# A change to a kernel

A Trainium2 kernel in raw Bass. Each change is traced through the code before it is run; then its result is given, and at the end why.

## The inputs

From the reference program:

~~~python
kernel_name = 'mk_gnn_ffn_d2_gnn_r32_84ba40'
~~~

The reference program's inputs, by name, type and shape:

~~~text
x: float32 [3125, 256]
src: int32 [50000]
dst: int32 [50000]
edge_attr_3: float32 [50000, 3]
edge_weight: float32 [50000]
L0_gnn_weight: float32 [256, 256]
L0_gnn_learnable_diag: float32 [256]
L0_gnn_bias: float32 [256]
L0_ffn_gate_w: float32 [256, 16]
L0_ffn_gate_b: float32 [16]
L0_ffn_w1: float32 [16, 256, 512]
L0_ffn_b1: float32 [16, 512]
L0_ffn_w2: float32 [16, 512, 256]
L0_ffn_b2: float32 [16, 256]
L0_ffn_gamma: float32 [256]
L0_ffn_beta: float32 [256]
L1_gnn_W: float32 [256, 256]
L1_gnn_a_src: float32 [8, 32]
L1_gnn_a_dst: float32 [8, 32]
L1_gnn_edge_W: float32 [256, 3]
L1_gnn_edge_b: float32 [256]
L1_gnn_bias: float32 [256]
L1_ffn_W1: float32 [256, 1024]
L1_ffn_b1: float32 [1024]
L1_ffn_Wg: float32 [1024, 8]
L1_ffn_bg: float32 [8]
L1_ffn_Wd: float32 [8, 1024, 256]
L1_ffn_bd: float32 [8, 256]
~~~

## The kernel

This version passes the check below. Parts that the changes do not touch are left out, as marked.

~~~python
import concourse.bass as bass
from concourse import mybir
from concourse.alu_op_type import AluOpType as ALU
from contextlib import ExitStack, contextmanager
F32 = mybir.dt.float32
I32 = mybir.dt.int32
BF16 = mybir.dt.bfloat16
ACT = mybir.ActivationFunctionType
AX = mybir.AxisListType.X
P = 128
N = 3125
C = 256
KC = C // P
NT = (N + P - 1) // P
# ... lines 15 to 20 left out
H, D = 8, 32
E0, F0 = 16, 512
E1, F1 = 8, 1024
FC0, FC1 = F0 // P, F1 // P
S0 = (2 * NPAD + E0 * (P - 1)) // P
S1 = (NPAD + E1 * (P - 1)) // P
# ... lines 27 to 36 left out
    def __init__(self, eng, sem):
        self.eng, self.sem, self.base, self.n = eng, sem, 0, 0
# ... lines 39 to 42 left out
    def turn(self, i, per):
        self.start, self.per = (self.base + self.n if not hasattr(self, "start") else self.start), per
        self.base, self.n = self.start + i * per, 0
# ... lines 46 to 49 left out
class Pool_:
    def __init__(self, nc, ctx, tag):
        self.nc, self.ctx, self.tag = nc, ctx, tag
    def sb(self, name, shape, dt=F32):
        return self.ctx.enter_context(self.nc.sbuf_tensor(f"{self.tag}_{name}", shape, dt))
    def ps(self, name, shape, dt=F32):
        return self.ctx.enter_context(self.nc.psum_tensor(f"{self.tag}_{name}", shape, dt))
    def sem(self, name):
        sem = self.nc.alloc_semaphore(f"{self.tag}_{name}")
        self.ctx.callback(spent.append, sem)
        return sem
spent = []
def reuse_semaphores(nc):
    nc.clear_and_free_semaphores(list(spent))
    spent.clear()
    nc.all_engine_barrier()
def bc(ap, at, n):
    shape = list(ap.shape)
    ap = ap.unsqueeze(at)
    return ap.broadcast_to(shape[:at] + [n] + shape[at:])
# ... lines 70 to 79 left out
    s_pool, s_chain = a.sem("pool"), a.sem("chain")
    with nc.Block() as block:
        @block.gpsimd
        def _(pool):
            nc.gpsimd.iota(cst["iota"][:], pattern=[[1, P]], base=0, channel_multiplier=0,
                           allow_small_or_imprecise_dtypes=True).then_inc(s_pool, 1)
            nc.gpsimd.iota(ip[:], pattern=[[0, 1]], base=0, channel_multiplier=1,
                           allow_small_or_imprecise_dtypes=True).then_inc(s_pool, 1)
        @block.vector
        def _(dve):
            link = Chain(dve, s_chain)
            dve.wait_ge(s_pool, 2)
            link(nc.vector.tensor_scalar(cst["lower"][:], cst["iota"][:], ip[:, 0:1], None, ALU.is_gt))
            link(nc.vector.tensor_scalar(cst["ident"][:], cst["iota"][:], ip[:, 0:1], None, ALU.is_equal))
            link(nc.vector.tensor_copy(cst["identb"][:], cst["ident"][:]))
            link(nc.vector.memset(cst["ones"][:], 1.0))
# ... lines 96 to 98 left out
    part = a.sb("part", [P, EJ], I32)
    nxt, falls, falls_ps = a.sb("nxt", [P, EJ], I32), a.sb("falls", [P, 1]), a.ps("falls_ps", [P, 512])
    s_in, s_chain, s_next, s_falls, s_sum, s_clear, s_dump = (
        a.sem(m) for m in ("in", "chain", "next", "falls", "sum", "clear", "dump"))
# ... lines 103 to 105 left out
        def _(pool):
            nc.gpsimd.memset(nxt[:], N).then_inc(s_clear, 1)
            nc.gpsimd.memset(x[:, NT - 1, :], 0.0).then_inc(s_clear, 1)
            nc.gpsimd.iota(dump[:].rearrange("p a q -> p (a q)"), pattern=[[P, 4 * G]], base=DUMP, channel_multiplier=1,
                           allow_small_or_imprecise_dtypes=True).then_inc(s_dump, 1)
            pool.wait_ge(s_dump, 1)
# ... lines 112 to 141 left out
        def _(pe):
            pe.wait_ge(s_falls, 1)
            nc.tensor.matmul(falls_ps[0:1, 0:1], cst["ones"][:EP, 0:1], falls[:EP], start=True, stop=True).then_inc(s_sum, 1)
def windows(link, V, cst, total_ps, w, bucket, starti, gb):
    K = NT
# ... lines 147 to 166 left out
def plan_edges(nc, a, A, cst, ek, rec1, tab1, mtab, mask, seen, buckets, starts, gbs, ewz):
    K = NT
    count, before = a.sb("count", [P, 2, K]), a.sb("before", [P, K])
# ... lines 170 to 172 left out
    first = a.sb("first", [P, K])
    fill, zero = a.sb("fill", [P, G, 8]), a.sb("zero", [P, G, RW])
    below_ps, total_ps = a.ps("below", [P, 512]), [a.ps(f"total{k}", [P, 512]) for k in range(2)]
    wn, enc, encb, rest = a.sb("wn", [P, KC, 3]), a.sb("enc", [4, C]), a.sb("encb", [4, 3, C], BF16), a.sb("rest", [4, C])
    turned = a.ps("turned", [P, 512])
    s_chain, s_count, s_sums, s_fill, s_tail, s_rec = (a.sem(m) for m in ("chain", "count", "sums", "fill", "tail", "rec"))
    s_wn, s_bias, s_turned, s_enc, s_zero, s_split, s_out = (
        a.sem(m) for m in ("wn", "bias", "turned", "enc", "zero", "split", "out"))
# ... lines 181 to 197 left out
        def _(pool):
            nc.gpsimd.memset(ewz[:], 0.0).then_inc(s_zero, 1)
            nc.gpsimd.memset(fill[:], 0.0).then_inc(s_fill, 1)
            pool.wait_ge(s_fill, 1)
            nc.gpsimd.memset(fill[:, :, 1], -1.0).then_inc(s_fill, 1)
            nc.gpsimd.memset(zero[:], 0.0).then_inc(s_fill, 1)
# ... lines 204 to 237 left out
                last = nc.tensor.transpose(turned[0:3, o * P:(o + 1) * P], wn[:, o, :], cst["ident"][:])
# ... lines 239 to 258 left out
    part, digit, pos = a.sb("part", [P, EJ], I32), a.sb("digit", [P, EJ]), a.sb("pos", [P, EJ], I32)
    before, count, total, base = (a.sb(m, [P, NT]) for m in ("before", "count", "total", "base"))
# ... lines 261 to 264 left out
    s_chain, s_count, s_sums, s_back, s_begin = (a.sem(m) for m in ("chain", "count", "sums", "back", "begin"))
# ... lines 266 to 307 left out
        def _(pe):
            with guarded(pe, only_if):
                for d, (shift, K) in enumerate(digits):
                    pe.wait_ge(s_count, d + 1)
                    nc.tensor.matmul(below_ps[:, 0:K], cst["lower"][:EP, :], count[:EP, 0:K], start=True, stop=True)
                    nc.tensor.matmul(total_ps[:, 0:K], cst["ones"][:EP, :], count[:EP, 0:K], start=True, stop=True).then_inc(s_sums, 1)
# ... lines 314 to 336 left out
def message_rows(nc, a, A, cst, n, tab1, starti, nbucket, gb, dump, mtab, etab, segtab, ix1, penn, wts, s_w1, s_wts):
    H8 = H
    RS, ES = 4, 8
# ... lines 340 to 358 left out
    s_store, s_segst = [a.sem(f"store{s}") for s in range(ES)], [a.sem(f"segst{s}") for s in range(2)]
    rows = sorted1[:].rearrange("p g (q r) -> p g q r", r=8)
# ... lines 361 to 363 left out
        at = groups(t)
        return sorted1[:, at[0]:at[-1] + 1, :].rearrange("p g (q r) -> p (g q) r", r=8)
    with nc.Block() as block:
# ... lines 367 to 535 left out
        def _(act):
            S = nc.scalar
# ... lines 538 to 602 left out
def message_sums(nc, a, cst, mtab, starti, nbucket, gb, agg, x, wts, s_wts):
    RS = 6
    rows = [a.sb(f"rows{s}", [P, G, RW]) for s in range(RS)]
    hot = [a.sb(f"hot{s}", [P, G, P]) for s in range(2)]
    low = [a.sb(f"low{s}", [P, G]) for s in range(2)]
    part = [a.ps(f"part{s}", [P, 512]) for s in range(2)]
    s_chain, s_hot, s_mm, s_took, s_bias = (a.sem(m) for m in ("chain", "hot", "mm", "took", "bias"))
# ... lines 610 to 612 left out
        def _(sp):
            for g in range(NG):
                at = sp.value_load(starti[0:1, g:g + 1], min_val=0, max_val=E)
                if g >= RS:
                    sp.wait_ge(s_mm, g - RS + 1)
                sp.dma_start(rows[g % RS][:].rearrange("p q r -> p (q r)"),
                             mtab[bass.ds(at, GE), :].rearrange("(p q) r -> p (q r)", p=P)).then_inc(s_rows[g % RS], 16)
        @block.gpsimd
        def _(pool):
            pool.wait_ge(s_wts, 16 * SMALL)
            nc.gpsimd.tensor_tensor(x[:], x[:], bc(wts["bi"][:], 1, NT), ALU.add).then_inc(s_bias, 1)
            pool.wait_ge(s_bias, 1)
# ... lines 625 to 634 left out
            def take(g):
                b = dve.value_load(gb[0:1, g:g + 1], min_val=0, max_val=NT - 1)
                to = agg[:, bass.ds(b, 1), :].rearrange("p a c -> p (a c)")
                dve.wait_ge(s_mm, g + 1)
                V.tensor_tensor(to, to, part[g % 2][:, 0:C], ALU.add).then_inc(s_took, 1)
                dve.wait_ge(s_took, g + 1)
# ... lines 641 to 657 left out
TB = 5
TURNS = NT // TB
HW = H * (D + 1)
HR = C + H
HN = C + H
HP = C + 2 * H
PF = 10
def layernorm(nc, tag, x, y, table=None, ready=None):
    def tile(of, i, b):
        return of[:, bass.ds(i * TB + b, 1), :].rearrange("p a c -> p (a c)")
    with ExitStack() as ctx:
# ... lines 669 to 671 left out
        s_stats, s_chain, s_var, s_std = a.sem("stats"), a.sem("chain"), a.sem("var"), a.sem("std")
        s_y, s_out = a.sem("y"), a.sem("out")
        with nc.Block() as block:
# ... lines 675 to 697 left out
            def _(act):
                act.wait_ge(s_var, 1)
                nc.scalar.activation(t0[:], var[:], ACT.Sqrt).then_inc(s_std, 1)
            @block.sync
            def _(sp):
                if table is not None:
                    sp.wait_ge(s_y, NT)
                    sp.dma_start(table.rearrange("(t p) c -> p t c", p=P), y[:]).then_inc(s_out, 16)
                    sp.wait_ge(s_out, 16)
def row_broadcast(sp, to, vec, sem):
    sp.dma_start(to, vec.unsqueeze(0).broadcast_to([P] + list(vec.shape))).then_inc(sem, 16)
SMALL = 9
def small_weights(sp, A, wts, sem):
    row_broadcast(sp, wts["dg"][:], A["L0_gnn_learnable_diag"], sem)
    row_broadcast(sp, wts["bi"][:], A["L0_gnn_bias"], sem)
    sp.dma_start(wts["w"][:], A["L0_gnn_weight"].rearrange("(k p) c -> p k c", p=P)).then_inc(sem, 16)
    sp.dma_start(wts["wg"][:], A["L0_ffn_gate_w"].rearrange("(k p) e -> p k e", p=P)).then_inc(sem, 16)
    row_broadcast(sp, wts["bg"][:], A["L0_ffn_gate_b"], sem)
    sp.dma_start(wts["b1"][0:E0 * FC0], A["L0_ffn_b1"].rearrange("e (f p) -> (e f) p", p=P)).then_inc(sem, 16)
    row_broadcast(sp, wts["ga"][:], A["L0_ffn_gamma"], sem)
# ... lines 718 to 731 stand in the diff
        link(V.tensor_tensor(var, st[:, :, 1], st[:, :, 4], ALU.subtract))
        link(V.tensor_tensor(var, var, var, ALU.mult))
        link(V.tensor_tensor(t0, st[:, :, 2], st[:, :, 5], ALU.add))
# ... lines 735 to 745 stand in the diff
        return V.tensor_scalar(to, row, self.mean[:, i:i + 1], self.t0[:, i:i + 1], ALU.subtract, ALU.mult)
def nodes0(nc, a, cst, wts, s_wts, x, n, agg, ntab, logits):
    two = range(2)
    xs, xt = [a.sb(f"xs{s}", [P, C]) for s in two], [a.sb(f"xt{s}", [P, C]) for s in two]
    nn, xg = [a.sb(f"nn{s}", [P, TB, C]) for s in two], [a.sb(f"xg{s}", [P, C]) for s in two]
    p_t, p_o, p_g = ([a.ps(f"{m}{s}", [P, 512]) for s in two] for m in ("p_t", "p_o", "p_g"))
    p_l, p_b = a.ps("p_l", [P, 512]), a.ps("p_b", [P, 512])
    norm = Norm(a, "norm")
    s_chain, s_dg, s_xs, s_t, s_xt, s_o, s_up, s_n, s_g, s_xg, s_l, s_took, s_b, s_b1 = (a.sem(m) for m in (
        "chain", "dg", "xs", "t", "xt", "o", "up", "n", "g", "xg", "l", "took", "b", "b1"))
    s_store = [a.sem(f"store{s}") for s in two]
    AHEAD, BEHIND = 2, 8
    with nc.Block() as block:
        @block.sync
        def _(sp):
            for c in range(TURNS):
                sp.wait_ge(s_n, (c + 1) * TB)
                sp.dma_start(ntab[c * TB * P:(c + 1) * TB * P].rearrange("(t p) c -> p t c", p=P),
                             nn[c % 2][:]).then_inc(s_store[c % 2], 16)
            for k in two:
                sp.wait_ge(s_store[k], 16 * ((TURNS - k + 1) // 2))
        @block.vector
        def _(dve):
# ... lines 769 to 779 left out
            def normalized(c):
                norm.scale(dve, link, V, c)
                if c >= 2:
                    dve.wait_ge(s_store[c % 2], 16 * (c // 2))
                    dve.wait_ge(s_g, (c - 1) * TB)
                for b in range(TB):
                    norm.apply(V, c * TB + b, nn[c % 2][:, b, :], x[:, c * TB + b, :]).then_inc(s_n, 1)
            def take(c):
                dve.wait_ge(s_l, (c + 1) * TB)
                V.tensor_tensor(logits[:, c * TB:(c + 1) * TB, :], p_l[:, 0:TB * E0].rearrange("p (t e) -> p t e", e=E0),
                                bc(wts["bg"][:], 1, TB), ALU.add).then_inc(s_took, 1)
# ... lines 791 to 809 left out
            def turn(i):
                pe.wait_ge(s_xs, i + 1)
                if i >= 2:
                    pe.wait_ge(s_xt, i - 1)
                for k in range(KC):
                    last = T.transpose(p_t[i % 2][:, k * P:(k + 1) * P], xs[i % 2][:, k * P:(k + 1) * P], cst["ident"][:])
                last.then_inc(s_t, 1)
# ... lines 817 to 854 left out
        def _(act):
            S = nc.scalar
            def copy_turned(i):
                act.wait_ge(s_t, i + 1)
                if i >= 2:
                    act.wait_ge(s_o, i - 1)
                S.copy(xt[i % 2][:], p_t[i % 2][:, 0:C]).then_inc(s_xt, 1)
# ... lines 862 to 880 left out
        top = [a.sb(f"top{r}", [P, NT]) for r in range(ranks)]
        eq, rev = a.sb("eq", [P, NT, K]), a.sb("rev", [P, K])
        s_chain, s_arg, s_exp = a.sem("chain"), a.sem("arg"), a.sem("exp")
# ... lines 884 to 910 left out
            def _(act):
                act.wait_ge(s_arg, 1)
                to = top[1] if ranks == 2 else logits
                nc.scalar.activation(to[:], to[:], ACT.Exp).then_inc(s_exp, 1)
def route(nc, a, cst, keys, ranks, K, S, experts, gather_at, scatter_at, first_load=None):
    J = ranks * NT
# ... lines 917 to 919 left out
    before, count, groups, ends, base = (a.sb(m, [P, K]) for m in ("before", "count", "groups", "ends", "base"))
    ti, posf, posi, part = a.sb("ti", [P, K], I32), a.sb("posf", [P, J]), a.sb("posi", [P, J], I32), a.sb("part", [P, J], I32)
# ... lines 922 to 924 left out
    JP = 5
    PARTS = J // JP
    hot, code = ([a.sb(f"{m}{s}", shape, BF16) for s in range(2)] for m, shape in (("hot", [P, JP, P]), ("code", [P, JP, 3, S])))
    at, late = a.sb("at", [P, S]), a.sb("late", [P, S])
    below_ps, total_ps, p_code = a.ps("below", [P, 512]), a.ps("total", [P, 512]), a.ps("p_code", [P, 512])
    s_pool, s_chain, s_count, s_sums, s_hot, s_code = (a.sem(m) for m in ("pool", "chain", "count", "sums", "hot", "code"))
    with nc.Block() as block:
        @block.gpsimd
        def _(pool):
            nc.gpsimd.iota(column[:], pattern=[[1, J]], base=0, channel_multiplier=0,
                           allow_small_or_imprecise_dtypes=True).then_inc(s_pool, 1)
            nc.gpsimd.iota(spare[:], pattern=[[P, S]], base=ranks * NPAD, channel_multiplier=1,
                           allow_small_or_imprecise_dtypes=True).then_inc(s_pool, 1)
        @block.sync
        def _(sp):
            if first_load is not None:
                first_load(sp)
# ... lines 942 to 1000 left out
def run_experts(nc, a, cst, tiles, count, experts, gather_at, scatter_at, rows_table, w1, b1t, FC, w2, b2, func, ytable,
                ready):
    RS = 3
    two, slots = range(2), range(RS)
    HB = (FC * P + 511) // 512
    rows, ys = [a.sb(f"rows{s}", [P, C]) for s in slots], [a.sb(f"ys{s}", [P, C]) for s in slots]
    xt, ht = [a.sb(f"xt{s}", [P, C]) for s in two], [a.sb(f"ht{s}", [P, FC, P]) for s in two]
    turned, y = [a.ps(f"turned{s}", [P, 512]) for s in two], [a.ps(f"y{s}", [P, 512]) for s in two]
    hidden = [a.ps(f"hidden{s}", [P, HB * 512]) for s in two]
    s_turned, s_xt, s_hidden, s_ht, s_y, s_ys, s_go = (
        a.sem(m) for m in ("turned", "xt", "hidden", "ht", "y", "ys", "go"))
    s_rows, s_out = ([a.sem(f"{m}{s}") for s in slots] for m in ("rows", "out"))
# ... lines 1013 to 1015 left out
    with nc.Block() as block:
        @block.gpsimd
        def _(pool):
            def gather(t):
                if t >= RS:
                    pool.wait_ge(s_turned, t - RS + 1)
                    pool.sem_inc(s_go, 1)
                nc.gpsimd.indirect_dma_start(
                    rows[t % RS][:], None, rows_table,
                    bass.IndirectOffsetOnAxis(ap=gather_at[:, t:t + 1], axis=0)).then_inc(s_rows[t % RS], 16)
            def scatter(t):
                pool.wait_ge(s_ys, t + 1)
                pool.sem_inc(s_go, 1)
                nc.gpsimd.indirect_dma_start(
                    ytable, bass.IndirectOffsetOnAxis(ap=scatter_at[:, t:t + 1], axis=0),
                    ys[t % RS][:], None).then_inc(s_out[t % RS], 16)
# ... lines 1032 to 1040 stand in the diff
        def _(dve):
            V = nc.vector
            def expert(t):
                return dve.value_load(experts[0:1, t:t + 1], min_val=0, max_val=count - 1)
            def bring(t, e):
                if t >= 2:
                    dve.wait_ge(s_hidden, t - 1)
                V.tensor_copy(own[t % 2][:], w1[:, bass.ds(e, 1)].rearrange("p a k f -> p (a k) f")).then_inc(s_own, 1)
            def emit(t, e):
                dve.wait_ge(s_y, t + 1)
                if t >= RS:
                    dve.wait_ge(s_out[t % RS], 16 * (t // RS))
# ... lines 1053 to 1067 left out
        def _(pe):
            T = nc.tensor
            def turn(t):
                pe.wait_ge(s_rows[t % RS], 16 * (t // RS + 1))
                if t >= 2:
                    pe.wait_ge(s_xt, t - 1)
                for k in range(KC):
                    last = T.transpose(turned[t % 2][:, k * P:(k + 1) * P], rows[t % RS][:, k * P:(k + 1) * P], cst["ident"][:])
                last.then_inc(s_turned, 1)
            def expert(t):
                return pe.value_load(experts[0:1, t:t + 1], min_val=0, max_val=count - 1)
            def first_products(t):
                of = w1 if fixed else own[t % 2]
# ... lines 1081 to 1090 left out
            def second_products(t, e):
                of = w2[:, bass.ds(e, 1)].rearrange("p a f c -> p (a f) c")
# ... lines 1093 to 1112 left out
        def _(act):
            S = nc.scalar
            def copy_rows(t):
                act.wait_ge(s_turned, t + 1)
                if t >= 2:
                    act.wait_ge(s_hidden, t - 1)
                S.copy(xt[t % 2][:], turned[t % 2][:, 0:C]).then_inc(s_xt, 1)
            def units(t):
                e = 0 if fixed else act.value_load(experts[0:1, t:t + 1], min_val=0, max_val=count - 1)
                act.wait_ge(s_hidden, t + 1)
                if t >= 2:
                    act.wait_ge(s_y, t - 1)
                for f in range(FC):
                    bias = b1t[:, 0, f:f + 1] if fixed else b1t[:, bass.ds(e, 1), f:f + 1].rearrange("p a b -> p (a b)")
                    last = S.activation(ht[t % 2][:, f, :], hidden[t % 2][:, f * P:(f + 1) * P], func, bias=bias)
                last.then_inc(s_ht, 1)
            copy_rows(0)
            copy_rows(1)
            for t in range(tiles):
# ... lines 1132 to 1160 stand in the diff
    rest = [a.sb(f"rest{s}", [P, HN]) for s in range(TB)]
    p_w = a.ps("p_w", [P, KC, C])
# ... lines 1163 to 1177 stand in the diff
                at = slice(c * TB * P, (c + 1) * TB * P)
                for r, of in enumerate((ytable[0:NPAD], ytable[NPAD:2 * NPAD], n_table)):
                    sp.dma_start(got[r][c % 2][:], of[at].rearrange("(t p) c -> p t c", p=P)).then_inc(s_got[c % 2], 16)
            def store(i):
                sp.wait_ge(s_row, i + 1)
                sp.dma_start(hdram[i * P:(i + 1) * P], row[i % 4][:, H:HP]).then_inc(s_out[i % 4], 16)
            load(0)
            load(1)
            sp.wait_ge(s_none, 1)
            sp.dma_start(hdram[ZROW:ZROW + 1], none[:]).then_inc(s_zero, 16)
# ... lines 1188 to 1195 left out
        def _(dve):
            link, V = Chain(dve, s_chain), nc.vector
            def combine(c):
                dve.wait_ge(s_got[c % 2], 48 * (c // 2 + 1))
                for b in range(TB):
                    i = c * TB + b
                    to = got[2][c % 2][:, b, :]
# ... lines 1203 to 1206 left out
            def update(c):
# ... lines 1208 to 1210 left out
                to = x[:, c * TB:(c + 1) * TB, :]
# ... lines 1212 to 1217 left out
            def normalized(c):
                again.scale(dve, link, V, c)
                if c >= 2:
                    dve.wait_ge(s_t, (c - 1) * TB)
                for b in range(TB):
                    again.apply(V, c * TB + b, n2[c % 2][:, b, :], x[:, c * TB + b, :]).then_inc(s_n, 1)
# ... lines 1224 to 1278 left out
        def _(act):
            S = nc.scalar
            def copy_turned(i):
                act.wait_ge(s_t, i + 1)
                if i >= 2:
                    act.wait_ge(s_o, i - 1)
                S.copy(xt[i % 2][:], p_t[i % 2][:, 0:C]).then_inc(s_xt, 1)
            def take(i):
# ... lines 1287 to 1296 left out
            def third(i):
# ... lines 1298 to 1304 left out
            for c in range(TURNS):
                if c + 2 < TURNS:
                    norm.root(act, S, c + 2)
                for i in range(c * TB, (c + 1) * TB):
                    copy_turned(i)
                    if i % TB:
                        take(i - 1)
                take((c + 1) * TB - 1)
                if c + 1 < TURNS:
                    again.root(act, S, c + 1)
                for i in range(c * TB, (c + 1) * TB):
                    second(i)
                for i in range(c * TB, (c + 1) * TB):
# ... lines 1318 to 1327 stand in the diff
        b = Pool_(nc, c1, "ffn0x")
        w2, b2b = b.sb("w2", [P, E0, FC0, C]), b.sb("b2b", [P, E0, C])
        experts, gather_at, scatter_at = b.sb("experts", [1, S0], I32), b.sb("gat", [P, S0], I32), b.sb("sat", [P, S0], I32)
        s_w2 = b.sem("w2")
        def load(sp):
            for e in range(E0):
                sp.dma_start(w2[:, e], A["L0_ffn_w2"][e].rearrange("(k p) c -> p k c", p=P)).then_inc(s_w2, 16)
            row_broadcast(sp, b2b[:], A["L0_ffn_b2"], s_w2)
        with ExitStack() as c2:
            keys = Pool_(nc, c2, "ffn0k").sb("keys", [P, 2 * NT])
            gate(nc, "gate0", cst, logits, E0, keys, [w[:] for w in wt])
            route(nc, Pool_(nc, c2, "route0"), cst, keys, 2, E0, S0, experts[:], gather_at[:], scatter_at[:], load)
        with ExitStack() as c2:
# ... lines 1341 to 1370 stand in the diff
    full = (NT - 1) * P
    with nc.Block() as block:
        @block.sync
        def _(sp):
            for c in range(TURNS):
                sp.dma_start(got[c][:], ytab[c * TB * P:(c + 1) * TB * P].rearrange("(t p) c -> p t c", p=P)).then_inc(s_got[c], 16)
            for c in range(TURNS):
                sp.wait_ge(s_x, (c + 1) * TB)
                lo, hi = c * TB, min((c + 1) * TB, NT - 1)
                sp.dma_start(out[lo * P:hi * P].rearrange("(t p) c -> p t c", p=P), x[:, lo:hi, :]).then_inc(s_out, 16)
            sp.dma_start(out[full:N], x[0:N - full, NT - 1, :]).then_inc(s_out, 16)
            sp.wait_ge(s_out, 16 * (TURNS + 1))
        @block.vector
        def _(dve):
            V = nc.vector
            for i in range(NT):
                c, b = i // TB, i % TB
# ... lines 1388 to 1470 stand in the diff
    link(V.tensor_copy(parts[1], rest))
    link(V.tensor_tensor(rest, rest, parts[1], ALU.subtract))
    link(V.tensor_copy(parts[2], rest))
def attention(nc, a, cst, etab, segtab, ewz, ix1, penn, gb, hparts, hdram, acc):
    RS, SE = 12, 10
    two = range(2)
    LAG = 7
    top = a.sb("top", [P, NT, H], BF16)
# ... lines 1479 to 1481 left out
    rows = a.sb("rows", [P, RS, G, HR])
    enc = [a.sb(f"enc{s}", [P, G, C]) for s in two]
    al = [a.sb(f"al{s}", [P, BC, H]) for s in two]
    run, rb, back = a.sb("run", [P, P]), a.sb("rb", [P, P]), a.sb("back", [P, P], BF16)
# ... lines 1486 to 1490 left out
    p_h = a.ps("p_h", [P, G, C])
# ... lines 1492 to 1500 left out
    s_rows, s_hz, s_seg = ([a.sem(f"{m}{s}") for s in range(k)] for m, k in (("rows", RS), ("hz", SE), ("seg", 2)))
# ... lines 1502 to 1507 left out
    with nc.Block() as block:
# ... lines 1509 to 1613 left out
        def _(act):
            S = nc.scalar
# ... lines 1616 to 1662 left out
        def _(dve):
# ... lines 1664 to 1717 left out
            def gathered(g, b):
                t, j = g // BG, g % BG
                to = acc[:, bass.ds(b, 1), :].rearrange("p a (h d) -> p (a h) d", d=D + 1)
# ... lines 1721 to 1728 left out
            for s in range(NG + LAG + 3):
# ... lines 1730 to 1736 left out
                if j == 1 and 0 < t <= NB:
                    maxima(t - 1, [held[g] for g in groups(t - 1)])
                if j == 2 and 0 < t <= NB:
                    differences(t - 1)
                if 0 <= s - LAG < NG:
                    messages(s - LAG)
                if 0 <= s - LAG - 1 < NG:
# ... lines 1744 to 1771 stand in the diff
        top = Pool_(nc, ctx, "top")
        cst = {n: top.sb(n, [P, P]) for n in ("iota", "lower", "ident", "ones")}
        cst["identb"], cst["ip"] = top.sb("identb", [P, P], BF16), top.sb("ip", [P, 1])
        with ExitStack() as c1:
            constants(nc, Pool_(nc, c1, "const"), cst)
        gb = [top.sb(f"gb{k}", [1, NG], I32) for k in range(2)]
        ix1, penn = top.sb("ix1", [P, NG, G], I32), top.sb("penn", [P, NG * G])
        ewz = top.sb("ewz", [P, G, C], BF16)
        s_x = top.sem("x_in")
        tab1 = nc.dram_tensor("tab1", (E + GE, 8), F32, kind="Internal").ap()
        mtab = nc.dram_tensor("mtab", (DUMP + 4 * GE, RW), F32, kind="Internal").ap()
        ntab = nc.dram_tensor("ntab", (NPAD, C), F32, kind="Internal").ap()
# ... lines 1784 to 1787 left out
        with ExitStack() as cx:
# ... lines 1789 to 1806 left out
            s_w1, s_wts = w.sem("w1"), w.sem("small")
            logits, wt = w.sb("logits", [P, NT, E0]), [w.sb(f"wt{r}", [P, NT]) for r in range(2)]
            with ExitStack() as ce:
                wts["w1"] = Pool_(nc, ce, "first").sb("w1", [P, E0, KC, F0])
                with ExitStack() as cn:
# ... lines 1812 to 1817 left out
                    with ExitStack() as c2:
                        message_rows(nc, Pool_(nc, c2, "msgs"), A, cst, n, tab1, starts[1], buckets[1], gb[1], dump, mtab,
                                     etab, segtab, ix1, penn, wts, s_w1, s_wts)
                    reuse_semaphores(nc)
                    with ExitStack() as c2:
                        agg = Pool_(nc, c2, "agg").sb("agg", [P, NT, C])
                        with ExitStack() as c3:
                            message_sums(nc, Pool_(nc, c3, "sums"), cst, mtab, starts[0], buckets[0], gb[0], agg, x, wts, s_wts)
# ... lines 1826 to 1844 stand in the diff
        'L1_ffn_W1', 'L1_ffn_b1', 'L1_ffn_Wg', 'L1_ffn_bg', 'L1_ffn_Wd', 'L1_ffn_bd']
_OUT = ((N, C), 'float32')
def kernel(**inputs):
    import numpy as np
    import concourse.bacc as bacc
    from concourse.bass_utils import run_bass_kernel_spmd
    nc = bacc.Bacc("TRN2", target_bir_lowering=False, num_devices=1)
# ... lines 1852 to 1860 left out
~~~

## The check

Each version is built for the chip and then run in the instruction-level simulator with its race detector on. The run must end, and the outputs must be finite and agree with the reference within bounds. A version can fail by a data race, a semaphore race, a deadlock, NaN or inf, wrong values, a read of memory that it has not written, or a refusal by the build. The simulator fills memory that was never written with NaN and refuses most reads of bytes that still belong to an earlier tile. The race detector takes semaphore waits and drains, with what follows from them, as order. Queue order serves between TensorE's matmuls and transposes, except in the row-tile case below; on another engine it does not order a compute instruction's write after an earlier compute instruction's read, whatever the distance. It also counts as data races, when nothing orders them, two engines on one PSUM bank and 32-partition quadrant, reads included; two matmuls from different row tiles of one tiling mode into one bank and quadrant; and two Pool instructions in which different Q7 cores both read or both write the same 16 partitions, the cores being counted from each operand's start partition. A wait on an engine's compute instruction covers its earlier compute instructions. Most reads of SBUF or PSUM bytes last written under another tensor's name are refused, padding included.

## Change 1, to the kernel above

~~~diff
--- before.py
+++ after.py
@@ -718,14 +718,17 @@
     row_broadcast(sp, wts["be"][:], A["L0_ffn_beta"], sem)
     sp.dma_start(wts["wn"][:], A["L1_gnn_W"].rearrange("(o p) c -> p o c", p=P)).then_inc(sem, 16)
 class Norm:
-    def __init__(self, a, tag):
+    def __init__(self, a, tag, per=None):
+        self.per = per or TB
         self.st = a.sb(f"{tag}_st", [P, NT, 6])
         self.mean, self.var, self.t0 = (a.sb(f"{tag}_{m}", [P, NT]) for m in ("mean", "var", "t0"))
         self.s_var, self.s_std = a.sem(f"{tag}_var"), a.sem(f"{tag}_std")
+    def of(self, c):
+        return slice(c * self.per, min(c * self.per + self.per, NT))
     def stats(self, link, V, i, row):
         link(V.bn_stats(self.st[:, i, :], row))
     def variance(self, link, V, c):
-        at = slice(c * TB, c * TB + TB)
+        at = self.of(c)
         st, mean, var, t0 = self.st[:, at], self.mean[:, at], self.var[:, at], self.t0[:, at]
         link(V.tensor_tensor(mean, st[:, :, 1], st[:, :, 4], ALU.add))
         link(V.tensor_scalar(mean, mean, 0.5, None, ALU.mult))
@@ -735,11 +738,11 @@
         link(V.tensor_scalar(t0, t0, 1.0 / C, EPS, ALU.mult, ALU.add))
         V.scalar_tensor_tensor(var, var, 0.25, t0, ALU.mult, ALU.add).then_inc(self.s_var, 1)
     def root(self, act, S, c):
-        at = slice(c * TB, c * TB + TB)
+        at = self.of(c)
         act.wait_ge(self.s_var, c + 1)
         S.activation(self.t0[:, at], self.var[:, at], ACT.Sqrt).then_inc(self.s_std, 1)
     def scale(self, dve, link, V, c):
-        at = slice(c * TB, c * TB + TB)
+        at = self.of(c)
         dve.wait_ge(self.s_std, c + 1)
         link(V.reciprocal(self.t0[:, at], self.t0[:, at]))
     def apply(self, V, i, to, row):
@@ -1032,9 +1035,9 @@
             for t in range(RS):
                 gather(t)
             for t in range(tiles):
-                scatter(t)
                 if t + RS < tiles:
                     gather(t + RS)
+                scatter(t)
             for s in slots:
                 pool.wait_ge(s_out[s], 16 * ((tiles - s + RS - 1) // RS))
         @block.vector
@@ -1132,29 +1135,11 @@
                 units(t)
                 if t + 2 < tiles:
                     copy_rows(t + 2)
-def load_biases(nc, a, cst, b1, b1t, b2, b2b):
-    rows = b1.shape[0] * b1.shape[1] // P
-    flat, turned = a.sb("flat", [rows, P]), a.ps("turned", [P, 512])
-    s_in, s_turned, s_done = a.sem("in"), a.sem("turned"), a.sem("done")
-    with nc.Block() as block:
-        @block.sync
-        def _(sp):
-            sp.dma_start(flat[:], b1.rearrange("e (f p) -> (e f) p", p=P)).then_inc(s_in, 16)
-            row_broadcast(sp, b2b[:], b2, s_done)
-            sp.wait_ge(s_done, 16)
-        @block.tensor
-        def _(pe):
-            pe.wait_ge(s_in, 16)
-            nc.tensor.transpose(turned[:, 0:rows], flat[:], cst["ident"][0:rows, 0:rows]).then_inc(s_turned, 1)
-        @block.scalar
-        def _(act):
-            act.wait_ge(s_turned, 1)
-            nc.scalar.copy(b1t[:].rearrange("p e f -> p (e f)"), turned[:, 0:rows]).then_inc(s_turned, 1)
 def nodes1(nc, a, cst, A, wts, s_wts, x, n_table, ytable, wt, hparts, hdram):
     two = range(2)
     got = [[a.sb(f"got{r}{s}", [P, TB, C]) for s in two] for r in range(3)]
     y, n2 = [a.sb(f"y{s}", [P, TB, C]) for s in two], [a.sb(f"n2{s}", [P, TB, C]) for s in two]
-    w, av = a.sb("w", [P, KC, HP]), a.sb("av", [P, 2, C])
+    w, av, bi = a.sb("w", [P, KC, HP]), a.sb("av", [P, 2, C]), a.sb("bi", [P, C])
     tmp, none = a.sb("tmp", [P, KC, C]), a.sb("none", [1, HR])
     xt = [a.sb(f"xt{s}", [P, C]) for s in two]
     row = [a.sb(f"row{s}", [P, HP]) for s in range(4)]
@@ -1163,15 +1148,16 @@
     p_t, p_o = ([a.ps(f"{m}{s}", [P, 512]) for s in two] for m in ("p_t", "p_o"))
     norm, again = Norm(a, "norm"), Norm(a, "again")
     (s_av, s_chain, s_none, s_pw, s_w, s_wa, s_tmp, s_n, s_t, s_xt, s_o, s_row, s_first, s_rest, s_second, s_left, s_third,
-     s_zero) = (a.sem(m) for m in (
+     s_zero, s_bi, s_sum) = (a.sem(m) for m in (
          "av", "chain", "none", "pw", "w", "wa", "tmp", "n", "t", "xt", "o", "row", "first", "rest", "second", "left",
-         "third", "zero"))
+         "third", "zero", "bi", "sum"))
     s_got, s_out = [a.sem(f"got{s}") for s in two], [a.sem(f"out{s}") for s in range(4)]
     with nc.Block() as block:
         @block.sync
         def _(sp):
             row_broadcast(sp, av[:, 0, :], A["L1_gnn_a_src"].rearrange("h d -> (h d)"), s_av)
             row_broadcast(sp, av[:, 1, :], A["L1_gnn_a_dst"].rearrange("h d -> (h d)"), s_av)
+            row_broadcast(sp, bi[:], A["L1_gnn_bias"], s_bi)
             def load(c):
                 if c >= 2:
                     sp.wait_ge(again.s_var, c - 1)
@@ -1318,10 +1304,21 @@
                     third(i)
         @block.gpsimd
         def _(pool):
-            for i in range(NT):
+            G_ = nc.gpsimd
+            def with_bias(c):
+                to = x[:, c * TB:(c + 1) * TB, :]
+                pool.wait_ge(s_n, (c + 1) * TB)
+                G_.tensor_tensor(to, to, bc(bi[:], 1, TB), ALU.add).then_inc(s_sum, 1)
+            def lefts(i):
                 pool.wait_ge(s_second, i + 1)
-                nc.gpsimd.tensor_tensor(rest[i % TB][:], rest[i % TB][:], hparts[:, i, 1, :], ALU.subtract).then_inc(s_left, 1)
+                G_.tensor_tensor(rest[i % TB][:], rest[i % TB][:], hparts[:, i, 1, :], ALU.subtract).then_inc(s_left, 1)
+            pool.wait_ge(s_bi, 16)
+            for c in range(TURNS):
+                for i in range(c * TB, (c + 1) * TB):
+                    lefts(i)
+                with_bias(c)
             pool.wait_ge(s_left, NT)
+            pool.wait_ge(s_sum, TURNS)
 def ffn0(nc, cst, A, wts, s_w1, x, ntab, logits, wt):
     ytab = nc.dram_tensor("ytab0", (2 * NPAD + S0 * P, C), F32, kind="Internal").ap()
     with ExitStack() as c1:
@@ -1341,30 +1338,21 @@
             run_experts(nc, Pool_(nc, c2, "exp0"), cst, S0, E0, experts, gather_at, scatter_at, ntab, wts["w1"][:], wts["b1t"],
                         FC0, w2, b2b, ACT.Relu, ytab, ((s_w1, 16 * E0), (s_w2, 16 * (E0 + 1))))
     return ytab
-def ffn1(nc, cst, A, x, n, ntab, out):
+def ffn1(nc, cst, x, ntab, out, front):
     ytab = nc.dram_tensor("ytab1", (NPAD + S1 * P, C), F32, kind="Internal").ap()
-    with ExitStack() as ctx:
-        a = Pool_(nc, ctx, "ffn1")
-        wt, w2 = a.sb("wt", [P, NT]), a.sb("w2", [P, E1, FC1, C])
-        s_w2 = a.sem("w2")
-        with ExitStack() as c1:
-            b = Pool_(nc, c1, "ffn1g")
-            w1, wg, bg = b.sb("w1", [P, KC, F1]), b.sb("wg", [P, FC1, E1]), b.sb("bg", [P, E1])
-            logits, keys = b.sb("logits", [P, NT, E1]), b.sb("keys", [P, NT])
-            experts, gather_at, scatter_at = b.sb("experts", [1, S1], I32), b.sb("gat", [P, S1], I32), b.sb("sat", [P, S1], I32)
-            b1t, b2b = b.sb("b1t", [P, 1, FC1]), b.sb("b2b", [P, E1, C])
-            with ExitStack() as c2:
-                load_biases(nc, Pool_(nc, c2, "bias1"), cst, A["L1_ffn_b1"].unsqueeze(0), b1t, A["L1_ffn_bd"], b2b)
-            with ExitStack() as c2:
-                gate_hidden(nc, Pool_(nc, c2, "hid1"), cst, A, n, w1, wg, bg, b1t, logits, w2, s_w2)
-            gate(nc, "gate1", cst, logits, E1, keys, [wt[:]])
-            with ExitStack() as c2:
-                route(nc, Pool_(nc, c2, "route1"), cst, keys, 1, E1, S1, experts[:], gather_at[:], scatter_at[:])
-            with ExitStack() as c2:
-                run_experts(nc, Pool_(nc, c2, "exp1"), cst, S1, E1, experts, gather_at, scatter_at, ntab, w1[:], b1t,
-                            FC1, w2, b2b, ACT.Gelu, ytab, ((s_w2, 16 * E1),))
-        with ExitStack() as c1:
-            finish(nc, Pool_(nc, c1, "ffn1c"), x, ytab, wt, out)
+    wt, w1, w2, b1t, b2b, logits, s_w2 = (front[m] for m in ("wt", "w1", "w2", "b1t", "b2b", "logits", "s_w2"))
+    with ExitStack() as c1:
+        k = Pool_(nc, c1, "ffn1k")
+        keys = k.sb("keys", [P, NT])
+        experts, gather_at, scatter_at = k.sb("experts", [1, S1], I32), k.sb("gat", [P, S1], I32), k.sb("sat", [P, S1], I32)
+        gate(nc, "gate1", cst, logits, E1, keys, [wt[:]])
+        with ExitStack() as c2:
+            route(nc, Pool_(nc, c2, "route1"), cst, keys, 1, E1, S1, experts[:], gather_at[:], scatter_at[:])
+        with ExitStack() as c2:
+            run_experts(nc, Pool_(nc, c2, "exp1"), cst, S1, E1, experts, gather_at, scatter_at, ntab, w1[:], b1t,
+                        FC1, w2, b2b, ACT.Gelu, ytab, ((s_w2, 16 * (E1 + 1)),))
+    with ExitStack() as c1:
+        finish(nc, Pool_(nc, c1, "ffn1c"), x, ytab, wt, out)
 def finish(nc, a, x, ytab, wt, out):
     got = [a.sb(f"got{s}", [P, TB, C]) for s in range(TURNS)]
     s_got, s_x, s_out = [a.sem(f"got{c}") for c in range(TURNS)], a.sem("x"), a.sem("out")
@@ -1388,83 +1376,160 @@
                 if b == 0:
                     dve.wait_ge(s_got[c], 16)
                 V.scalar_tensor_tensor(x[:, i, :], got[c][:, b, :], wt[:, i:i + 1], x[:, i, :], ALU.mult, ALU.add).then_inc(s_x, 1)
-def gate_hidden(nc, a, cst, A, n, w1, wg, bg, b1t, logits, w2, s_w2):
-    TN = TB * P // 2
-    xs, xt = a.sb("xs", [P, TB, C]), a.sb("xt", [P, KC, TB * P])
-    ht = a.sb("ht", [P, FC1, 2, TN])
-    turned = a.ps("turned", [P, TB + 1, C])
-    hidden = a.ps("hidden", [P, 4, 512])
-    out = a.ps("out", [P, 512])
-    s_in, s_xs, s_turned, s_xt, s_hidden, s_ht, s_out, s_took = (
-        a.sem(m) for m in ("in", "xs", "turned", "xt", "hidden", "ht", "out", "took"))
+CT = 4
+CTURNS = (NT + CT - 1) // CT
+def hidden1(nc, a, cst, A, x, acc, n, ntab, front):
+    w1, w2, b1t, b2b, logits, s_w2 = (front[m] for m in ("w1", "w2", "b1t", "b2b", "logits", "s_w2"))
+    two = range(2)
+    HS = 4
+    den, part = a.sb("den", [P, NT, H]), [a.sb(f"part{s}", [P, C]) for s in two]
+    flat, wg, bg = a.sb("flat", [FC1, P]), a.sb("wg", [P, FC1, E1]), a.sb("bg", [P, E1])
+    xt, ht = [a.sb(f"xt{s}", [P, KC, CT * P]) for s in two], [a.sb(f"ht{s}", [P, CT * P]) for s in two]
+    flip = [a.sb(f"flip{s}", [E1, CT * P]) for s in two]
+    p_t = [a.ps(f"p_t{s}", [P, 512]) for s in two]
+    p_h = [a.ps(f"p_h{s}", [P, 512]) for s in range(HS)]
+    p_g, p_l = a.ps("p_g", [P, 512]), a.ps("p_l", [P, 512])
+    norm = Norm(a, "norm", CT)
+    s_chain, s_in, s_b1, s_bt, s_n, s_t, s_xt, s_h, s_ht, s_g, s_flip, s_l, s_took = (a.sem(m) for m in (
+        "chain", "in", "b1", "bt", "n", "t", "xt", "h", "ht", "g", "flip", "l", "took"))
+    s_store = a.sem("store")
+    def tiles(c):
+        return range(c * CT, min(c * CT + CT, NT))
+    def wide(c):
+        return len(tiles(c)) * P
     with nc.Block() as block:
         @block.sync
         def _(sp):
+            sp.dma_start(flat[:], A["L1_ffn_b1"].rearrange("(f p) -> f p", p=P)).then_inc(s_in, 16)
             sp.dma_start(w1[:], A["L1_ffn_W1"].rearrange("(k p) f -> p k f", p=P)).then_inc(s_in, 16)
             sp.dma_start(wg[:], A["L1_ffn_Wg"].rearrange("(k p) e -> p k e", p=P)).then_inc(s_in, 16)
             row_broadcast(sp, bg[:], A["L1_ffn_bg"], s_in)
             for e in range(E1):
                 sp.dma_start(w2[:, e], A["L1_ffn_Wd"][e].rearrange("(k p) c -> p k c", p=P)).then_inc(s_w2, 16)
+            row_broadcast(sp, b2b[:], A["L1_ffn_bd"], s_w2)
+            for c in range(CTURNS):
+                lo, hi = tiles(c)[0], tiles(c)[-1] + 1
+                sp.wait_ge(s_n, hi)
+                sp.dma_start(ntab[lo * P:hi * P].rearrange("(t p) c -> p t c", p=P), n[:, lo:hi, :]).then_inc(s_store, 16)
+            sp.wait_ge(s_store, 16 * CTURNS)
         @block.vector
         def _(dve):
-            V = nc.vector
-            dve.wait_ge(s_in, 48)
-            V.tensor_copy(xs[:], n[:, 0:TB, :]).then_inc(s_xs, 1)
-            with dve.Fori(0, TURNS - 1) as i:
-                dve.wait_ge(s_turned, i + 1)
-                V.tensor_copy(xs[:], n[:, bass.ds((i + 1) * TB, TB), :]).then_inc(s_xs, 1)
-                dve.wait_ge(s_out, i + 1)
-                V.tensor_tensor(logits[:, bass.ds(i * TB, TB), :], out[:, 0:TB * E1].rearrange("p (t e) -> p t e", e=E1),
-                                bc(bg[:], 1, TB), ALU.add).then_inc(s_took, 1)
-            dve.wait_ge(s_out, TURNS)
-            V.tensor_tensor(logits[:, NT - TB:NT, :], out[:, 0:TB * E1].rearrange("p (t e) -> p t e", e=E1),
-                            bc(bg[:], 1, TB), ALU.add).then_inc(s_took, 1)
+            link, V = Chain(dve, s_chain), nc.vector
+            sums = acc[:].rearrange("p t (h d) -> p t h d", d=D + 1)
+            def nodes(c):
+                for i in tiles(c):
+                    to = part[i % 2]
+                    link(V.tensor_tensor(to[:].rearrange("p (h d) -> p h d", d=D), sums[:, i, :, 0:D],
+                                         bc(den[:, i, :], 2, D), ALU.mult))
+                    link(V.tensor_tensor(x[:, i, :], x[:, i, :], to[:], ALU.add))
+                    norm.stats(link, V, i, x[:, i, :])
+                norm.variance(link, V, c)
+            def normalized(c):
+                norm.scale(dve, link, V, c)
+                for i in tiles(c):
+                    norm.apply(V, i, n[:, i, :], x[:, i, :]).then_inc(s_n, 1)
+            def take(c):
+                lo, hi = tiles(c)[0], tiles(c)[-1] + 1
+                dve.wait_ge(s_l, c + 1)
+                V.tensor_tensor(logits[:, lo:hi, :], p_l[:, 0:(hi - lo) * E1].rearrange("p (t e) -> p t e", e=E1),
+                                bc(bg[:], 1, hi - lo), ALU.add).then_inc(s_took, 1)
+            link(V.tensor_scalar(den[:], sums[:, :, :, D], 1e-10, None, ALU.max))
+            link(V.reciprocal(den[:], den[:]))
+            nodes(0)
+            for c in range(CTURNS):
+                if c + 1 < CTURNS:
+                    nodes(c + 1)
+                normalized(c)
+            dve.wait_ge(s_in, 64)
+            for c in range(CTURNS):
+                take(c)
+            dve.wait_ge(s_took, CTURNS)
         @block.tensor
         def _(pe):
-            pe.wait_ge(s_in, 48)
-            def turn(i, first=False):
-                pe.wait_ge(s_xs, i + 1)
-                for b in range(TB):
-                    for k in range(KC):
-                        last = nc.tensor.transpose(turned[:, b, k * P:(k + 1) * P], xs[:, b, k * P:(k + 1) * P],
-                                                   cst["ident"][:])
-                last.then_inc(s_turned, 1)
-                pe.wait_ge(s_xt, i + 1)
-                for f in range(FC1):
-                    if not (first and f < 2):
-                        pe.wait_ge(s_ht, i * FC1 + f - 1)
-                    for m in range(2):
-                        for k in range(KC):
-                            last = nc.tensor.matmul(hidden[:, f % 2 * 2 + m, 0:TN], w1[:, k, f * P:(f + 1) * P],
-                                                    xt[:, k, m * TN:(m + 1) * TN], start=(k == 0), stop=(k == KC - 1))
-                    last.then_inc(s_hidden, 1)
-                pe.wait_ge(s_ht, (i + 1) * FC1)
-                if not first:
-                    pe.wait_ge(s_took, i)
-                for b in range(TB):
-                    for f in range(FC1):
-                        last = nc.tensor.matmul(out[:, b * E1:(b + 1) * E1],
-                                                ht[:, f].rearrange("p m n -> p (m n)")[:, b * P:(b + 1) * P],
-                                                wg[:, f, :], start=(f == 0), stop=(f == FC1 - 1))
-                last.then_inc(s_out, 1)
-            turn(0, first=True)
-            with pe.Fori(1, TURNS) as i:
+            T = nc.tensor
+            def turn(i):
+                pe.wait_ge(s_n, i + 1)
+                if i >= 2:
+                    pe.wait_ge(s_xt, i - 1)
+                for k in range(KC):
+                    last = T.transpose(p_t[i % 2][:, k * P:(k + 1) * P], n[:, i, k * P:(k + 1) * P], cst["ident"][:])
+                last.then_inc(s_t, 1)
+            def hidden(j):
+                c, f = j // FC1, j % FC1
+                pe.wait_ge(s_xt, tiles(c)[-1] + 1)
+                if j >= HS:
+                    pe.wait_ge(s_ht, j - HS + 1)
+                for k in range(KC):
+                    last = T.matmul(p_h[j % HS][:, 0:wide(c)], w1[:, k, f * P:(f + 1) * P], xt[c % 2][:, k, 0:wide(c)],
+                                    start=(k == 0), stop=(k == KC - 1))
+                last.then_inc(s_h, 1)
+            def gates(j):
+                c, f = j // FC1, j % FC1
+                pe.wait_ge(s_ht, j + 1)
+                if f == 0 and c:
+                    pe.wait_ge(s_flip, c)
+                T.matmul(p_g[0:E1, 0:wide(c)], wg[:, f, :], ht[j % 2][:, 0:wide(c)], start=(f == 0),
+                         stop=(f == FC1 - 1)).then_inc(s_g, 1)
+            def back(c):
+                pe.wait_ge(s_flip, c + 1)
+                if c:
+                    pe.wait_ge(s_took, c)
+                for b in range(len(tiles(c))):
+                    last = T.transpose(p_l[:, b * E1:(b + 1) * E1], flip[c % 2][:, b * P:(b + 1) * P],
+                                       cst["ident"][0:E1, 0:E1])
+                last.then_inc(s_l, 1)
+            pe.wait_ge(s_in, 64)
+            T.transpose(p_l[:, 0:FC1], flat[:], cst["ident"][0:FC1, 0:FC1]).then_inc(s_b1, 1)
+            for i in tiles(0):
                 turn(i)
+            for j in range(CTURNS * FC1):
+                c, f = j // FC1, j % FC1
+                hidden(j)
+                if c + 1 < CTURNS and f >= 3 and f - 3 < len(tiles(c + 1)):
+                    turn(tiles(c + 1)[f - 3])
+                if j:
+                    gates(j - 1)
+                if c and f == 2:
+                    back(c - 1)
+            gates(CTURNS * FC1 - 1)
+            back(CTURNS - 1)
         @block.scalar
         def _(act):
-            def turn(i, first=False):
-                act.wait_ge(s_turned, i + 1)
-                nc.scalar.copy(xt[:].rearrange("p k (b n) -> p b k n", b=TB),
-                               turned[:, 0:TB, :].rearrange("p b (k n) -> p b k n", k=KC)).then_inc(s_xt, 1)
-                if not first:
-                    act.wait_ge(s_out, i)
-                for f in range(FC1):
-                    act.wait_ge(s_hidden, i * FC1 + f + 1)
-                    nc.scalar.activation(ht[:, f], hidden[:, f % 2 * 2:f % 2 * 2 + 2, 0:TN], ACT.Gelu,
-                                         bias=b1t[:, 0, f:f + 1]).then_inc(s_ht, 1)
-            turn(0, first=True)
-            with act.Fori(1, TURNS) as i:
-                turn(i)
+            S = nc.scalar
+            def copy_turned(i):
+                c, b = i // CT, i % CT
+                act.wait_ge(s_t, i + 1)
+                if c >= 2 and b == 0:
+                    act.wait_ge(s_h, (c - 1) * FC1)
+                S.copy(xt[c % 2][:, :, b * P:(b + 1) * P], p_t[i % 2][:, 0:C].rearrange("p (k m) -> p k m", k=KC)).then_inc(s_xt, 1)
+            def units(j):
+                c, f = j // FC1, j % FC1
+                act.wait_ge(s_h, j + 1)
+                if j >= 2:
+                    act.wait_ge(s_g, j - 1)
+                S.activation(ht[j % 2][:, 0:wide(c)], p_h[j % HS][:, 0:wide(c)], ACT.Gelu, bias=b1t[:, 0, f:f + 1]).then_inc(s_ht, 1)
+            def flips(c):
+                act.wait_ge(s_g, (c + 1) * FC1)
+                if c >= 2:
+                    act.wait_ge(s_l, c - 1)
+                S.copy(flip[c % 2][:, 0:wide(c)], p_g[0:E1, 0:wide(c)]).then_inc(s_flip, 1)
+            act.wait_ge(s_b1, 1)
+            S.copy(b1t[:, 0, :], p_l[:, 0:FC1]).then_inc(s_bt, 1)
+            act.wait_ge(s_bt, 1)
+            norm.root(act, S, 0)
+            norm.root(act, S, 1)
+            for i in tiles(0):
+                copy_turned(i)
+            for j in range(CTURNS * FC1):
+                c, f = j // FC1, j % FC1
+                units(j)
+                if c and f == 0:
+                    flips(c - 1)
+                if f == 1 and c + 2 < CTURNS:
+                    norm.root(act, S, c + 2)
+                if c + 1 < CTURNS and f >= 3 and f - 3 < len(tiles(c + 1)):
+                    copy_turned(tiles(c + 1)[f - 3])
+            flips(CTURNS - 1)
 def split(link, V, parts, rest, src):
     link(V.tensor_copy(parts[0], src))
     link(V.tensor_tensor(rest, src, parts[0], ALU.subtract))
@@ -1744,28 +1809,6 @@
                     gathered(s - LAG - 1, held.pop(s - LAG - 1))
                 if s < NG and (j == BG - 1 or s == NG - 1):
                     alphas(t)
-def gnn1_sums(nc, a, A, x, acc):
-    bi, den = a.sb("bi", [P, C]), a.sb("den", [P, NT, H])
-    s_in, s_chain = a.sem("in"), a.sem("chain")
-    with nc.Block() as block:
-        @block.sync
-        def _(sp):
-            row_broadcast(sp, bi[:], A["L1_gnn_bias"], s_in)
-        @block.vector
-        def _(dve):
-            link, V = Chain(dve, s_chain), nc.vector
-            out = acc[:].rearrange("p t (h d) -> p t h d", d=D + 1)
-            link(V.tensor_scalar(den[:], out[:, :, :, D], 1e-10, None, ALU.max))
-            link(V.reciprocal(den[:], den[:]))
-            for i in range(TURNS):
-                t = i * TB
-                part = out[:, t:t + TB, :, 0:D]
-                to = x[:, t:t + TB, :]
-                link(V.tensor_tensor(part, part, bc(den[:, t:t + TB, :], 3, D), ALU.mult))
-                link(V.tensor_tensor(to.rearrange("p t (h d) -> p t h d", d=D),
-                                     to.rearrange("p t (h d) -> p t h d", d=D), part, ALU.add))
-            dve.wait_ge(s_in, 16)
-            link(V.tensor_tensor(x[:], x[:], bc(bi[:], 1, NT), ALU.add))
 def build(nc, A, out):
     spent.clear()
     with ExitStack() as ctx:
@@ -1826,19 +1869,22 @@
                         nodes0(nc, Pool_(nc, c2, "upd0"), cst, wts, s_wts, x, n, agg, ntab, logits)
                 ytab = ffn0(nc, cst, A, wts, s_w1, x, ntab, logits, wt)
             reuse_semaphores(nc)
+            acc = Pool_(nc, cx, "sum").sb("acc", [P, NT, HW])
             with ExitStack() as c0:
                 hparts = Pool_(nc, c0, "heads").sb("parts", [P, NT, 3, HN], BF16)
                 with ExitStack() as c1:
                     nodes1(nc, Pool_(nc, c1, "upd1"), cst, A, wts, s_wts, x, ntab, ytab, wt, hparts, hdram)
-                acc = Pool_(nc, c0, "sum").sb("acc", [P, NT, HW])
                 with ExitStack() as c1:
                     attention(nc, Pool_(nc, c1, "att"), cst, etab, segtab, ewz, ix1, penn, gb[1], hparts, hdram, acc)
-                reuse_semaphores(nc)
-                with ExitStack() as c1:
-                    gnn1_sums(nc, Pool_(nc, c1, "gnn1"), A, x, acc)
-        n = top.sb("n1", [P, NT, C])
-        layernorm(nc, "ln3", x, n, ntab)
-        ffn1(nc, cst, A, x, n, ntab, out)
+            reuse_semaphores(nc)
+            f = Pool_(nc, cx, "ffn1")
+            front = dict(wt=f.sb("wt", [P, NT]), w1=f.sb("w1", [P, KC, F1]), w2=f.sb("w2", [P, E1, FC1, C]),
+                         b1t=f.sb("b1t", [P, 1, FC1]), b2b=f.sb("b2b", [P, E1, C]), logits=f.sb("logits", [P, NT, E1]),
+                         s_w2=f.sem("w2"))
+            with ExitStack() as c0:
+                n = Pool_(nc, c0, "nodes1").sb("n", [P, NT, C])
+                hidden1(nc, Pool_(nc, c0, "hid1"), cst, A, x, acc, n, ntab, front)
+            ffn1(nc, cst, x, ntab, out, front)
 _INS = ['x', 'src', 'dst', 'edge_attr_3', 'edge_weight', 'L0_gnn_weight', 'L0_gnn_learnable_diag', 'L0_gnn_bias',
         'L0_ffn_gate_w', 'L0_ffn_gate_b', 'L0_ffn_w1', 'L0_ffn_b1', 'L0_ffn_w2', 'L0_ffn_b2', 'L0_ffn_gamma',
         'L0_ffn_beta', 'L1_gnn_W', 'L1_gnn_a_src', 'L1_gnn_a_dst', 'L1_gnn_edge_W', 'L1_gnn_edge_b', 'L1_gnn_bias',
~~~

### Trace

1. The hunks in order.
- `Norm` gains `per` and `of(c)`. Its three slices become `slice(c*per, min(c*per+per, NT))`, on st, mean, var, t0.
- `run_experts`, Pool: `gather(t + RS)` now precedes `scatter(t)` (rows, ys, s_rows, s_out, s_turned, s_ys).
- `load_biases` is removed. `nodes1` gains `bi`, `s_bi`, `s_sum` and a Pool add of the bias into x.
- `ffn1` takes a dict `front`. Its gate, route and experts no longer sit beside n, and ready becomes `16 * (E1 + 1)`.
- `gate_hidden` is replaced by `hidden1`: eight PSUM tiles, CT = 4, CTURNS = 7, Norm with per 4, 14 semaphores.
- `gnn1_sums` is removed. `build` moves `acc` to cx ahead of `nodes1`, and allocates `front` and n under cx.

2. Norm. With the default `per`, `of(c)` is slice(5c, 5c+5), as before. With per 4, c = 0 gives 0:4, c = 3 gives 12:16, c = 6 gives 24:25. All 25 columns are covered once, and the `[P, 1]` slice is legal.

3. Pool order in run_experts. Could `gather(t+3)` wait for something that needs `scatter(t)`? It waits `s_turned >= t+1`, that is `turn(t)`. That needs `s_rows` of gather t and `s_xt >= t-1`. `copy_rows(t-2)` leads to hidden products of t-4 and to earlier outputs, and `emit(t-2)` needs only scatter t-5. No path reaches scatter t in the printed lines. The slot `rows[t % 3]` is free once `turn(t)` has signalled. Closed.

4. nodes1 bias. `pool.wait_ge(s_n, (c+1)*TB)` comes before `G_.tensor_tensor(to, to, bc(bi...))` on x tiles 5c to 5c+4. The printed readers of those tiles are the update and `again.apply`, both on Vector before that s_n value. `bc(bi[:], 1, TB)` is [P, 5, C], both operands are SBUF, and s_bi 16 covers one DMA. For c = 0 Pool does lefts 0 to 4 first. Each needs s_second, which sits behind n2 of the same chunk, so the s_n wait adds no cycle. The end waits s_sum 5. Whether an unseen line reads x later cannot be judged from the print.

5. Space. In `hidden1`, per partition: x 25,600; acc 25*264*4 = 26,400; front about 82,850 (w2 65,536, w1 8,192, b2b 8,192); n 25,600; hid1 about 21,000. The sum is about 181 KB, plus constants and small weights, under the roughly 208 KiB the Trainium skill gives as usable (SBUF page). The total cannot be closed because of left-out lines. PSUM is 2 + 4 + 1 + 1 = 8 banks, exactly the number there are.

6. ready. `s_w2` gets 8 weight DMAs and one b2b broadcast, 9*16 = 144 = 16*(E1+1). b2b and w2 lie in `front`, so they outlive the block in which they are still landing.

7. hidden1, start. s_in receives flat, w1, wg, bg: 64. PE waits 64, transposes flat [8, 128] into `p_l[:, 0:8]`, and increments s_b1. ACT copies it to b1t and waits s_bt. The next write of p_l is `back(0)`, behind `s_flip >= 1`, a later ACT instruction, so that bank is ordered. Then ACT runs `root(0)` and `root(1)`. Vector's `nodes(0)` and `nodes(1)` need nothing from ACT, so s_var reaches 2 and s_std reaches 2.

8. hidden1, rings. p_t[i % 2]: `turn(i)` waits `s_xt >= i-1`. p_h[j % 4]: `hidden(j)` waits `s_ht >= j-3`. ht[j % 2]: `units(j)` waits `s_g >= j-1`, and PE issues `gates(j-2)` in its iteration j-1, ahead of need. p_g: gates at f = 0 wait `s_flip >= c`. At j = 8 PE does hidden(8) and gates(7); ACT does units(8), then flips(0) with s_g 8; PE at j = 9 does gates(8) with s_flip 1. xt[c % 2]: the first copy of chunk 2 waits s_h 8, all of chunk 0. Each slot is closed by its own wait.

9. Does p_l, a single buffer, keep pace? `back(c)` has `if c: pe.wait_ge(s_took, c)`. Only `take` increments s_took. Vector's body is `nodes(0)`, then seven trips of nodes(c+1) and `normalized(c)`, then `dve.wait_ge(s_in, 64)`, and only then `take(c)` for all c. So `take(0)` comes after `normalized(6)`.

10. What does `normalized(6)` need? `norm.scale` waits `s_std >= 7`. ACT issues root(0) and root(1) up front, and root(c+2) at f = 1 of turn c: root(2) at j = 1, root(3) at j = 9, root(4) at j = 17, root(5) at j = 25, root(6) at j = 33. Each sits behind `units(j)`, which waits `s_h >= j+1`.

11. How far does PE get? `back(c-1)` is called at f = 2 when c > 0. At j = 10 it is back(0), with no s_took wait. At j = 18 (c = 2, f = 2) PE issues hidden(18), giving s_h = 19, then gates(17), then back(1): s_flip >= 2 is met by flips(1) at ACT's j = 16, then `s_took >= 1`.

12. The state at that point. ACT can do units(18), raising s_ht to 19, then blocks at units(19) on s_h 20. It has issued roots 0 to 4, so s_std = 5. Vector finishes normalized(4), runs nodes(6) in the next trip, and blocks in normalized(5) on s_std >= 6. PE waits for take(0), take(0) for normalized(5) and (6), normalized(5) for root(5) at ACT's j = 25, and that for hidden(19) and on from PE. The cycle is closed: PE, Vector, ACT. Sync also stops, with s_n at 20 where chunk 5 needs 24.

13. Could timing avoid it? Every link is program order on one engine plus a wait with one source. Vector has no other take, and root(5) is not hoisted. The 7 turns against 2 roots ahead make it independent of speed.

14. Remaining places. The removal of `gnn1_sums` takes its own wait away with it; its divide and add are in `nodes(c)`, and its bias is in nodes1. Shapes agree: `sums[:, i, :, 0:D]` is [P, 8, 32] and `bc(den[:, i, :], 2, D)` is [P, 8, 32]. acc is written in attention as before, under the same name.

15. Weighing. The printed parts of the earlier stages show no fault that would be met before `hidden1`. Inside it, the take loop placed after all normalizations meets the single p_l buffer at back(1), which stops every schedule. The forecast is a hang in `hidden1` with PE waiting on `took`, ahead of any value comparison.

Verdict before the run: it deadlocks (chance of passing: 3 in 100).

### Result

The version deadlocked.

~~~text
DeadlockException: Deadlock detected!
simulate(): machine quiescent with 20 timeline(s) still parked — deadlock:
  core 0 I-49770: parked on SemWait { wait: SyncWait { sync_type: semaphore, id: 114, ant_name: Some("hid1_n"), wait_mode: sem_ge_imm, wait_value: Some(24), wait_reg: None }, receive_overhead_ns: 0 }
  core 0 I-50057: parked on SemWait { wait: SyncWait { sync_type: semaphore, id: 119, ant_name: Some("hid1_norm_std"), wait_mode: sem_ge_imm, wait_value: Some(6), wait_reg: None }, receive_overhead_ns: 7 }
  core 0 I-50250: parked on SemWait { wait: SyncWait { sync_type: semaphore, id: 128, ant_name: Some("hid1_took"), wait_mode: sem_ge_imm, wait_value: Some(1), wait_reg: None }, receive_overhead_ns: 29 }
[cut]
~~~

## Trying a fix

Step 12 found this cycle: `hid1_took` at 1 is PE in `back(1)`, `hid1_norm_std` at 6 Vector in `normalized(5)`, `hid1_n` at 24 Sync. The list is cut. `take(c - 2)` must follow `normalized(c)`; keeping single-buffered `p_l`, that leaves the PSUM count unchanged.

~~~diff
--- before.py
+++ after.py
@@ -1441,6 +1441,8 @@
                     nodes(c + 1)
                 normalized(c)
-            dve.wait_ge(s_in, 64)
-            for c in range(CTURNS):
+                if c >= 2:
+                    dve.wait_ge(s_in, 64)
+                    take(c - 2)
+            for c in range(CTURNS - 2, CTURNS):
                 take(c)
             dve.wait_ge(s_took, CTURNS)
~~~

`take(c - 2)` needs `back(c - 2)` at j = 8(c - 1) + 2, hence only normalized chunks up to c - 1 and earlier takes. It also waits on no root beyond `root(c)`, whose variance is done. The tail supplies takes 5 and 6, so `s_took` reaches 7. No tile or semaphore is added. The risk is a fault in later stages that the hang hid, such as the experts reading `front`; the printed waits cover them. Chance of passing: 85 in 100.

The patched version passed the check.

The pass confirms that the interleaved takes end the cycle; the patched version was not run on a chip. It cures the fault and keeps the change, giving up Vector's run of all normalizations ahead of the takes. "`take(c - 2)` must follow `normalized(c)`" is too strong: by the printed waits, `take(c - 1)` there would also break the cycle. "the printed waits cover them" guesses: the waits on `ready` are left out.

## Why change 1 failed

The rule comes from the code: a wait is met only if its increment can issue without that wait having passed. `back(c)` holds `pe.wait_ge(s_took, c)`, and only `take` increments s_took. The replaced `gate_hidden` took each output but the last inside its Vector loop, and its PE waited for no take after that loop, so its `s_took` wait closed no such cycle.

A chip would hang too: the Trainium skill's page on debugging hangs names an unsatisfiable set of semaphore waits as a cause.

The trace in hindsight. The forecast was right, and steps 9 to 12 decided it. Step 3 called the Pool order closed although the main loops of PE and Vector in `run_experts` are left out. Step 4 left later readers of x in `nodes1` open and placed s_second by lines left out. Step 14 took the writing of acc in attention from lines left out, and step 5 could not close the space total. The stop inside `hid1` shows that the build and the earlier stages did not stop this run, and the patched version's pass settles these doubts for the check. The trace named no second fault, and the run of the patched version showed none.

To carry over. When a change splits one engine's work into a full first loop and a later draining loop, look for another engine's wait on the drain's semaphore, and trace whether the first loop needs, directly or through a third engine as here through ACT, anything that engine issues after that wait.
